# A change to a kernel

A Trainium2 kernel in Tile for eight cores. Each change is traced through the code before it is run; then its result is given, and at the end why.

## The inputs

From the reference program:

~~~python
kernel_name = 'mk_hybrid_d1_jaxref_r8_c53c1b'
~~~

The reference program's inputs, by name, type and shape, before any split over the cores:

~~~text
L0_attn_a_input_tensor: bfloat16 [8, 256, 128]
L0_attn_a_qkv_weight: bfloat16 [384, 128]
L0_attn_a_qkv_bias: bfloat16 [384]
L0_attn_a_out_weight: bfloat16 [128, 128]
L0_attn_a_out_bias: bfloat16 [128]
L0_attn_b_Wkqv: bfloat16 [16, 128, 264]
L0_attn_b_bkqv: bfloat16 [16, 264]
L0_attn_b_Wp: bfloat16 [128, 128]
L0_attn_b_bp: bfloat16 [128]
L0_ffn_router_w: bfloat16 [8, 128]
L0_ffn_router_b: bfloat16 [8]
L0_ffn_gate_w: bfloat16 [8, 512, 128]
L0_ffn_up_w: bfloat16 [8, 512, 128]
L0_ffn_down_w: bfloat16 [8, 128, 512]
~~~

## The kernel

This version passes the check below. Lines that stand in the diff are not repeated here, as marked.

~~~python
import math
from concourse import mybir
# ... lines 3 to 35 stand in the diff
                            pattern=[[1, 128]], channel_multiplier=-1)
def loads(nc, k, ins):
    sb = k.const
    xs = sb.tile([128, 2, 128], BF, name="xs")
    nc.sync.dma_start(out=xs[:], in_=ins["L0_attn_a_input_tensor"][0].rearrange("(t p) d -> p t d", t=2))
    k.xs = [xs[:, t] for t in range(2)]
    k.wqn = sb.tile([128, 3, 128], BF, name="wqn")
    nc.scalar.dma_start(out=k.wqn[:], in_=ins["L0_attn_a_qkv_weight"].rearrange("(a p) d -> p a d", p=128))
    k.row = sb.tile([1, 776], BF, name="row")
    nc.scalar.dma_start(out=k.row[0:1, 0:384], in_=ins["L0_attn_a_qkv_bias"][:].unsqueeze(0))
    nc.scalar.preload_act_table(AF.Exp)
    k.won = sb.tile([128, 128], BF, name="won")
    nc.sync.dma_start(out=k.won[:], in_=ins["L0_attn_a_out_weight"][:, :])
    k.rwn = sb.tile([8, 128], BF, name="rwn")
    nc.sync.dma_start(out=k.rwn[:], in_=ins["L0_ffn_router_w"][:, :])
    k.bqn = sb.tile([16, 128], BF, name="bqn")
    nc.sync.dma_start(out=k.bqn[:], in_=ins["L0_attn_b_bkqv"][:, 128:256])
    k.gT = sb.tile([128, 1, 4096], BF, name="gT")
    nc.sync.dma_start_transpose(out=k.gT[:], in_=ins["L0_ffn_gate_w"].rearrange("e f h -> (e f) h"))
    nc.sync.dma_start(out=k.row[0:1, 384:512], in_=ins["L0_attn_a_out_bias"][:].unsqueeze(0))
    nc.sync.dma_start(out=k.row[0:1, 640:648], in_=ins["L0_ffn_router_b"][:].unsqueeze(0))
    k.kqT = sb.tile([128, 2, 2048], BF, name="kqT")
    nc.sync.dma_start_transpose(out=k.kqT[:], in_=ins["L0_attn_b_Wkqv"].rearrange("h d e -> (h d) e")[:, 0:256])
    k.uT = sb.tile([128, 1, 4096], BF, name="uT")
    nc.sync.dma_start_transpose(out=k.uT[:], in_=ins["L0_ffn_up_w"].rearrange("e f h -> (e f) h"))
    k.dT = sb.tile([128, 4, 1024], BF, name="dT")
    nc.sync.dma_start_transpose(out=k.dT[:], in_=ins["L0_ffn_down_w"].rearrange("e h f -> (e h) f"))
    k.wvb = sb.tile([128, 16, 8], BF, name="wvb")
    nc.sync.dma_start(out=k.wvb[:], in_=ins["L0_attn_b_Wkqv"][:, :, 256:264].rearrange("h d e -> d h e"))
    k.wp = sb.tile([128, 128], BF, name="wp")
    nc.sync.dma_start(out=k.wp[:], in_=ins["L0_attn_b_Wp"][:, :])
# ... lines 67 to 364 stand in the diff
                for t in range(2):
                    cc.wait_inc(cc.sems[t], 16, acquire=[every[t][:]])
                    nc.sync.dma_start(out=out[:, t * 128:(t + 1) * 128, :].rearrange("r p d -> p r d"), in_=every[t][:])
~~~

## The check

Each version is built for the chip and then run in the instruction-level simulator with its race detector on. The run must end, and the outputs must be finite and agree with the reference within bounds. A version can fail by a data race, a semaphore race, a deadlock, NaN or inf, wrong values, a read of memory that it has not written, or a refusal by the build. The simulator fills memory that was never written with NaN and refuses most reads of bytes that still belong to an earlier tile. Tile gives a tile its slot at its first write; tiles of one tag take their slots in the order in which the code first writes them, while other ready work may be reordered; a deadlock over slots is found when the kernel is built.

## Change 1, to the kernel above

~~~diff
--- before.py
+++ after.py
@@ -3,33 +3,174 @@
 import concourse.bass as bass
 AF = mybir.ActivationFunctionType
 ALU = mybir.AluOpType
-AX = mybir.AxisListType
 BF = mybir.dt.bfloat16
 F32 = mybir.dt.float32
+U32 = mybir.dt.uint32
 C8 = ("core_a", "core_b", "hbm")
 EPS = 1e-5
-H = 16
 def input_shard_spec():
     return {"L0_attn_a_input_tensor": (C8, None, None)}
 class K:
     pass
+class Bank:
+    def __init__(self, cls):
+        self.cls, self.users, self.bank, self.t = cls, [], None, None
+    def f(self, n=512):
+        return self.t[:, 0:n]
+    def b(self, n=1024):
+        return self.t[:].bitcast(BF)[:, 0:n]
+class Op:
+    __slots__ = ("alts", "preds", "succ", "prio", "bias", "banks", "new", "start", "end", "eng", "idx", "fn", "up", "nm")
+LAT = {"PE": 196, "ACT": 165, "DVE": 165, "POOL": 165, "IN": 0}
+OWN = {"PE": 64, "ACT": 120, "DVE": 90, "POOL": 90, "IN": 0}
+GAP = {"PE": 0, "ACT": 10, "DVE": 55, "POOL": 60, "IN": 0}
+BANKS = {"sc": (0, 1, 2, 3), "misc": (4, 5), "acc": (6, 7)}
+class Sched:
+    def __init__(self):
+        self.ops, self.lastw, self.readers, self.bias = [], {}, {}, 0
+    def op(self, alts, R, W, after=(), nm=""):
+        o = Op()
+        o.alts, o.bias, o.banks, o.new, o.idx, o.nm = alts, self.bias, [], [], len(self.ops), nm
+        preds = set(after)
+        for k in R:
+            assert k in self.lastw, k
+            preds.add(self.lastw[k])
+            self.readers.setdefault(k, []).append(o)
+        for k in W:
+            if k in self.lastw:
+                preds.add(self.lastw[k])
+            preds.update(self.readers.get(k, ()))
+            self.lastw[k], self.readers[k] = o, []
+        preds.discard(o)
+        for k in list(R) + list(W):
+            v = k if isinstance(k, Bank) else k[0] if isinstance(k, tuple) and isinstance(k[0], Bank) else None
+            if v is not None and v not in o.banks:
+                o.banks.append(v)
+                if not v.users:
+                    o.new.append(v)
+                v.users.append(o)
+        o.preds = sorted(preds, key=lambda p: p.idx)
+        self.ops.append(o)
+        return o
+    def given(self, t, *W):
+        return self.op({"IN": (t, None)}, (), W)
+    def pe(self, cost, R, W, fn, **kw):
+        return self.op({"PE": (cost, fn)}, R, W, **kw)
+    def act(self, cost, R, W, fn, **kw):
+        return self.op({"ACT": (cost, fn)}, R, W, **kw)
+    def dve(self, cost, R, W, fn, **kw):
+        return self.op({"DVE": (cost, fn)}, R, W, **kw)
+    def pool(self, cost, R, W, fn, **kw):
+        return self.op({"POOL": (cost, fn)}, R, W, **kw)
+    def solve(self):
+        ops = self.ops
+        for o in ops:
+            o.succ = []
+        for o in ops:
+            for p in o.preds:
+                p.succ.append(o)
+        for o in reversed(ops):
+            c = min(a[0] for a in o.alts.values())
+            o.up = c + max([s.up + 200 for s in o.succ], default=0)
+            o.prio = o.up + o.bias
+        for o in ops:
+            o.start = None
+        free = dict.fromkeys(LAT, 0)
+        bank_free = [0] * 8
+        holder = [None] * 8
+        left = {o: len(o.preds) for o in ops}
+        ready = [o for o in ops if not o.preds]
+        order = []
+        def avail(v, eng):
+            best = None
+            for b in BANKS[v.cls]:
+                h = holder[b]
+                if h is None:
+                    t = 0
+                elif all(u.start is not None for u in h.users):
+                    t = max(u.end + (OWN if u.eng == eng else LAT)[u.eng] for u in h.users)
+                else:
+                    continue
+                if best is None or t < best[0]:
+                    best = (t, b)
+            return best
+        while ready:
+            cand = []
+            for o in ready:
+                for eng, (cost, _) in o.alts.items():
+                    if eng == "IN":
+                        cand.append((0, eng, o, cost, []))
+                        continue
+                    t = free[eng]
+                    for p in o.preds:
+                        t = max(t, p.end + (OWN if p.eng == eng else LAT)[p.eng])
+                    slots = []
+                    for v in o.new:
+                        a = avail(v, eng)
+                        if a is None:
+                            t = None
+                            break
+                        t = max(t, a[0])
+                        slots.append((v, a[1]))
+                    if t is not None:
+                        cand.append((t, eng, o, cost, slots))
+            assert cand, ("stuck", [o.nm for o in ready])
+            m = {}
+            for c in cand:
+                m[c[1]] = min(m.get(c[1], 1e18), c[0])
+            eng = min(m, key=lambda e: (m[e], e))
+            t, eng, o, cost, slots = max((c for c in cand if c[1] == eng and c[0] <= m[eng] + 80),
+                                         key=lambda c: (c[2].prio, -c[2].idx))
+            o.start, o.end, o.eng, o.fn = t, t + cost, eng, o.alts[eng][1]
+            if eng != "IN":
+                free[eng] = t + cost + GAP[eng]
+            for v, b in slots:
+                v.bank, holder[b] = b, v
+            order.append(o)
+            ready.remove(o)
+            for s in o.succ:
+                left[s] -= 1
+                if not left[s]:
+                    ready.append(s)
+        assert len(order) == len(ops)
+        self.order = sorted(order, key=lambda o: (o.start, o.idx))
+        return max(o.end for o in ops)
+    def emit(self, banks):
+        for o in self.order:
+            for v in o.new:
+                v.t = banks[v.bank]
+            if o.fn:
+                o.fn()
 def consts(nc, k):
     sb = k.const
     k.idb = sb.tile([128, 128], BF, name="idb")
     nc.gpsimd.memset(k.idb[:], 1.0)
     nc.gpsimd.affine_select(out=k.idb[:], in_=k.idb[:], compare_op=ALU.is_equal, fill=0.0, base=0,
                             pattern=[[-1, 128]], channel_multiplier=1)
+    k.wrm = sb.tile([128, 512], BF, name="wrm")
+    nc.vector.memset(k.wrm[:], 0.5)
     k.half = sb.tile([128, 2], F32, name="half")
     nc.gpsimd.memset(k.half[:], -0.5)
     k.wqk = sb.tile([128, 2, 16, 32], BF, name="wqk")
-    nc.vector.memset(k.wqk[:].rearrange("p a h j -> p (a h j)").bitcast(mybir.dt.uint32), 0)
+    nc.vector.memset(k.wqk[:].rearrange("p a h j -> p (a h j)").bitcast(U32), 0)
+    k.bqp = sb.tile([1, 16, 32], BF, name="bqp")
+    nc.vector.memset(k.bqp[:], 0.0)
+    k.ones = sb.tile([1, 128], BF, name="ones")
+    nc.vector.memset(k.ones[:], 1.0)
+    k.va = []
+    for n in range(4):
+        v = sb.tile([128, 16, 9], BF, name="va%d" % n)
+        nc.vector.memset(v[:, :, 8:9], 1.0)
+        k.va.append(v)
+def consts2(nc, k):
+    sb = k.const
     k.idf = sb.tile([128, 128], F32, name="idf")
     nc.gpsimd.tensor_copy(k.idf[:], k.idb[:])
-    k.ones = sb.tile([1, 128], BF, name="ones")
-    nc.gpsimd.memset(k.ones[:], 1.0)
-    k.iota8 = sb.tile([128, 8], F32, name="iota8")
+    k.idh = sb.tile([128, 128], BF, name="idh")
+    nc.gpsimd.tensor_scalar(k.idh[:], k.idb[:], 0.5, None, ALU.mult)
+    k.iota = sb.tile([128, 2, 8], U32, name="iota")
     for e in range(8):
-        nc.gpsimd.memset(k.iota8[:, e:e + 1], float(e))
+        nc.gpsimd.memset(k.iota[:, :, e:e + 1], e)
     k.cmask = sb.tile([128, 128], BF, name="cmask")
     nc.gpsimd.memset(k.cmask[:], 1.0)
     nc.gpsimd.affine_select(out=k.cmask[:], in_=k.cmask[:], compare_op=ALU.is_ge, fill=0.0, base=0,
@@ -67,298 +208,371 @@
     nc.sync.dma_start(out=k.row[0:1, 512:640], in_=ins["L0_attn_b_bp"][:].unsqueeze(0))
     nc.sync.dma_start(out=k.row[0:1, 648:776].rearrange("p (h e) -> p h e", h=16),
                       in_=ins["L0_attn_b_bkqv"][:, 256:264].unsqueeze(0))
-def prep(nc, k):
-    sb, ps = k.const, k.ps_misc
-    pt = ps.tile([128, 1024], BF, name="pt", tag="misc")
-    for a in range(3):
-        nc.tensor.transpose(pt[:, a * 128:(a + 1) * 128], k.wqn[:, a], k.idb[:])
-    nc.vector.tensor_copy(k.wqk[:, :, :, 0:8], pt[:, 0:256].rearrange("p (a h j) -> p a h j", a=2, j=8))
-    k.wv = sb.tile([128, 128], BF, name="wv")
-    nc.scalar.copy(k.wv[:], pt[:, 256:384])
-    k.bqp = sb.tile([1, 16, 32], BF, name="bqp")
-    nc.gpsimd.memset(k.bqp[:], 0.0)
-    nc.gpsimd.tensor_copy(k.bqp[:, :, 0:8], k.row[0:1, 0:128].rearrange("p (h j) -> p h j", j=8))
-    pb = ps.tile([128, 512], F32, name="pb", tag="misc")
-    for g in range(4):
-        nc.tensor.matmul(pb[:, g:g + 1], lhsT=k.bqp[0:1, 4 * g:4 * g + 4, :].rearrange("p a b -> p (a b)"),
-                         rhs=k.ones[0:1, 0:1], start=True, stop=True)
-    k.bq = sb.tile([128, 4], F32, name="bq")
-    nc.vector.tensor_copy(k.bq[:], pb[:, 0:4])
-def prep_late(nc, k):
-    sb, ps = k.const, k.ps_misc
-    pt = ps.tile([128, 1024], BF, name="pt2", tag="misc")
-    nc.tensor.transpose(pt[:, 0:128], k.won[:], k.idb[:])
-    nc.tensor.transpose(pt[:, 128:136], k.rwn[:], k.idb[0:8, 0:8])
-    nc.tensor.transpose(pt[:, 136:152], k.bqn[:], k.idb[0:16, 0:16])
-    k.late = sb.tile([128, 152], BF, name="late")
-    nc.vector.tensor_copy(k.late[:], pt[:, 0:152])
-    k.woT, k.rwT, k.bqbT = k.late[:, 0:128], k.late[:, 128:136], k.late[:, 136:152]
-def prep_b(nc, k):
-    sb = k.const
-    k.M = sb.tile([128, 16, 128], BF, name="M")
-    for r in range(4):
-        pm = k.ps_sc.tile([128, 512], F32, name="pm", tag="sc")
-        for j in range(4):
-            h = 4 * r + j
-            nc.tensor.matmul(pm[:, j * 128:(j + 1) * 128], lhsT=k.kqT[:, 1, h * 128:(h + 1) * 128],
-                             rhs=k.kqT[:, 0, h * 128:(h + 1) * 128], start=True, stop=True)
-        nc.scalar.copy(k.M[:, 4 * r:4 * r + 4].rearrange("p a b -> p (a b)"), pm[:])
-    pc = k.ps_sc.tile([128, 512], F32, name="pc", tag="sc")
-    for h in range(16):
-        nc.tensor.matmul(pc[:, h:h + 1], lhsT=k.kqT[:, 0, h * 128:(h + 1) * 128], rhs=k.bqbT[:, h:h + 1],
-                         start=True, stop=True)
-    k.cb = sb.tile([128, 16], BF, name="cb")
-    nc.scalar.copy(k.cb[:], pc[:, 0:16])
-def ln_T(nc, k, x, nm, lo=False):
-    wk = k.work
-    st = wk.tile([128, 6], F32, name="st" + nm)
-    mv = wk.tile([128, 2], F32, name="mv" + nm)
-    rs = wk.tile([128, 1], F32, name="rs" + nm)
-    dt = F32 if lo else BF
-    xn = wk.tile([128, 128], dt, name=("xnf" if lo else "xn") + nm)
-    nc.vector.bn_stats(st[:], x)
-    nc.vector.bn_aggr(mv[:], st[:])
-    nc.vector.tensor_scalar(rs[:], mv[:, 1:2], EPS, None, ALU.add)
-    nc.gpsimd.tensor_tensor(rs[:], rs[:], k.half[:, 0:1], ALU.pow)
-    nc.vector.tensor_scalar(xn[:], x, mv[:, 0:1], rs[:], ALU.subtract, ALU.mult)
-    pt = k.ps_misc.tile([128, 512 if lo else 1024], dt, name="ptx", tag="misc")
-    nc.tensor.transpose(pt[:, 0:128], xn[:], (k.idf if lo else k.idb)[:])
-    xT = wk.tile([128, 128], BF, name="xT" + nm)
-    nc.vector.tensor_copy(xT[:], pt[:, 0:128])
-    if not lo:
-        return xT
-    xl = wk.tile([128, 128], BF, name="xl" + nm)
-    nc.vector.tensor_tensor(xl[:], pt[:, 0:128], xT[:], ALU.subtract)
-    return xT, xl
-def attn_tail(nc, k, po, wT, brow, x, xout, nm):
-    wk = k.work
-    pp = k.ps_misc.tile([128, 512], F32, name="pp", tag="misc")
-    rc = wk.tile([128, 16, 1], F32, name="rc" + nm)
-    nc.vector.reciprocal(rc[:], po[:, :, 8:9])
-    on = wk.tile([128, 128], BF, name="on" + nm)
-    nc.vector.tensor_tensor(on[:].rearrange("p (h j) -> p h j", j=8), po[:, :, 0:8],
-                            rc[:].to_broadcast([128, 16, 8]), ALU.mult)
-    pt = k.ps_misc.tile([128, 1024], BF, name="pto", tag="misc")
-    nc.tensor.transpose(pt[:, 0:128], on[:], k.idb[:])
-    oT = wk.tile([128, 128], BF, name="oT" + nm)
-    nc.vector.tensor_copy(oT[:], pt[:, 0:128])
-    nc.tensor.matmul(pp[:, 0:128], lhsT=k.ones[0:1, 0:128], rhs=brow, start=True, stop=False)
-    nc.tensor.matmul(pp[:, 0:128], lhsT=oT[:], rhs=wT, start=False, stop=True)
-    nc.vector.tensor_tensor(xout, pp[:, 0:128], x, ALU.add)
-def values(nc, k, xT, wv, brow, nm):
-    va = k.work.tile([128, 16, 9], BF, name="va" + nm)
-    nc.gpsimd.memset(va[:, :, 8:9], 1.0)
-    pv = k.ps_misc.tile([128, 512], F32, name="pv", tag="misc")
-    nc.tensor.matmul(pv[:, 0:128], lhsT=k.ones[0:1, 0:128], rhs=brow, start=True, stop=False)
-    nc.tensor.matmul(pv[:, 0:128], lhsT=xT[:], rhs=wv, start=False, stop=True)
-    nc.vector.tensor_copy(va[:, :, 0:8], pv[:, 0:128].rearrange("p (h j) -> p h j", j=8))
-    return va
-class AttnA:
-    def __init__(self, nc, k, x, xout):
-        self.nc, self.k, self.x, self.xout = nc, k, x, xout
-        wk = k.work
-        xT = [ln_T(nc, k, x[t], "a%d" % t) for t in range(2)]
-        prep(nc, k)
-        self.q, self.k_ = [], []
-        for t in range(2):
-            for a, lst in ((0, self.q), (1, self.k_)):
-                pq = k.ps_sc.tile([128, 512], F32, name="pq", tag="sc")
-                for g in range(4):
-                    nc.tensor.matmul(pq[:, g * 128:(g + 1) * 128],
-                                     lhsT=k.wqk[:, a, 4 * g:4 * g + 4, :].rearrange("p a b -> p (a b)"),
-                                     rhs=xT[t][:], start=True, stop=True)
-                dst = wk.tile([128, 4, 128], BF, name="qk%d%d" % (a, t))
-                if a == 0:
-                    nc.vector.tensor_tensor(dst[:], pq[:].rearrange("p (g n) -> p g n", g=4),
-                                            k.bq[:].unsqueeze(2).to_broadcast([128, 4, 128]), ALU.add)
-                else:
-                    nc.scalar.copy(dst[:].rearrange("p g n -> p (g n)"), pq[:])
-                lst.append(dst)
-        self.va = [values(nc, k, xT[t], k.wv[:], k.row[0:1, 256:384], "a%d" % t) for t in range(2)]
-    def tile(self, qt):
-        nc, k = self.nc, self.k
-        po = k.ps_acc.tile([128, 16, 9], F32, name="po", tag="acc")
+def warm(nc, k, t, n):
+    for _ in range(n):
+        nc.tensor.matmul(t[:], lhsT=k.idb[:], rhs=k.wrm[:], start=True, stop=True)
+class Net:
+    def __init__(self, nc, k, s):
+        self.nc, self.k, self.s = nc, k, s
+    def tile(self, shape, dt, name):
+        return self.k.work.tile(shape, dt, name=name)
+    def prep(self):
+        nc, k, s = self.nc, self.k, self.s
+        k.wv = self.tile([128, 128], BF, "wv")
+        k.bq = self.tile([128, 4], F32, "bq")
+        k.late = self.tile([128, 152], BF, "late")
+        k.woT, k.rwT, k.bqbT = k.late[:, 0:128], k.late[:, 128:136], k.late[:, 136:152]
+        pt = Bank("misc")
+        def tr():
+            for a in range(3):
+                nc.tensor.transpose(pt.b()[:, a * 128:(a + 1) * 128], k.wqn[:, a], k.idb[:])
+        s.pe(200, ["wqn"], [pt], tr)
+        s.dve(330, [pt], ["wqk"], lambda: nc.vector.tensor_copy(
+            k.wqk[:, :, :, 0:8], pt.b()[:, 0:256].rearrange("p (a h j) -> p a h j", a=2, j=8)))
+        s.act(158, [pt], ["wv"], lambda: nc.scalar.copy(k.wv[:], pt.b()[:, 256:384]))
+        s.pool(200, ["row0"], ["bqp"], lambda: nc.gpsimd.tensor_copy(
+            k.bqp[:, :, 0:8], k.row[0:1, 0:128].rearrange("p (h j) -> p h j", j=8)))
+        pb = Bank("misc")
+        def bias():
+            for g in range(4):
+                nc.tensor.matmul(pb.f()[:, g:g + 1], lhsT=k.bqp[0:1, 4 * g:4 * g + 4, :].rearrange("p a b -> p (a b)"),
+                                 rhs=k.ones[0:1, 0:1], start=True, stop=True)
+        s.pe(110, ["bqp"], [pb], bias)
+        s.dve(70, [pb], ["bq"], lambda: nc.vector.tensor_copy(k.bq[:], pb.f(4)))
+    def prep_late(self):
+        nc, k, s = self.nc, self.k, self.s
+        pt = Bank("misc")
+        def tr():
+            nc.tensor.transpose(pt.b()[:, 0:128], k.won[:], k.idb[:])
+            nc.tensor.transpose(pt.b()[:, 128:136], k.rwn[:], k.idb[0:8, 0:8])
+            nc.tensor.transpose(pt.b()[:, 136:152], k.bqn[:], k.idb[0:16, 0:16])
+        s.pe(130, ["late0"], [pt], tr)
+        s.dve(150, [pt], ["late"], lambda: nc.vector.tensor_copy(k.late[:], pt.b()[:, 0:152]))
+    def prep_b(self):
+        nc, k, s = self.nc, self.k, self.s
+        k.M = self.tile([128, 16, 128], BF, "M")
+        k.cb = self.tile([128, 16], F32, "cb")
+        def unit(r):
+            pm = Bank("sc")
+            def mm():
+                for j in range(4):
+                    h = 4 * r + j
+                    nc.tensor.matmul(pm.f()[:, j * 128:(j + 1) * 128], lhsT=k.kqT[:, 1, h * 128:(h + 1) * 128],
+                                     rhs=k.kqT[:, 0, h * 128:(h + 1) * 128], start=True, stop=True)
+            s.pe(264, ["kqT"], [pm], mm)
+            dst = k.M[:, 4 * r:4 * r + 4].rearrange("p a b -> p (a b)")
+            s.op({"ACT": (478, lambda: nc.scalar.copy(dst, pm.f())),
+                  "DVE": (602, lambda: nc.vector.tensor_copy(dst, pm.f()))}, [pm], [("M", r)])
+        for r in range(4):
+            unit(r)
+        pc = Bank("sc")
+        def mm():
+            for h in range(16):
+                nc.tensor.matmul(pc.f()[:, h:h + 1], lhsT=k.kqT[:, 0, h * 128:(h + 1) * 128], rhs=k.bqbT[:, h:h + 1],
+                                 start=True, stop=True)
+        s.pe(420, ["kqT", "late"], [pc], mm)
+        s.dve(75, [pc], ["cb"], lambda: nc.vector.tensor_copy(k.cb[:], pc.f(16)))
+    def ln(self, x, xk, nm, lo=False):
+        nc, k, s = self.nc, self.k, self.s
+        dt = F32 if lo else BF
+        st, mv, rs = self.tile([128, 6], F32, "st" + nm), self.tile([128, 2], F32, "mv" + nm), self.tile([128, 1], F32, "rs" + nm)
+        xn = self.tile([128, 128], dt, "xn" + nm)
+        xT = self.tile([128, 128], BF, "xT" + nm)
+        s.dve(195, [xk], ["st" + nm], lambda: nc.vector.bn_stats(st[:], x))
+        s.dve(75, ["st" + nm], ["mv" + nm], lambda: nc.vector.bn_aggr(mv[:], st[:]))
+        s.pool(505, ["mv" + nm], ["rs" + nm], lambda: nc.gpsimd.scalar_tensor_tensor(
+            rs[:], mv[:, 1:2], EPS, k.half[:, 0:1], ALU.add, ALU.pow))
+        s.dve(200, [xk, "rs" + nm], ["xn" + nm], lambda: nc.vector.tensor_scalar(
+            xn[:], x, mv[:, 0:1], rs[:], ALU.subtract, ALU.mult))
+        pt = Bank("misc")
+        v = (lambda: pt.f(128)) if lo else (lambda: pt.b(128))
+        s.pe(220 if lo else 66, ["xn" + nm], [pt], lambda: nc.tensor.transpose(v(), xn[:], (k.idf if lo else k.idb)[:]))
+        alts = {"DVE": (202 if lo else 131, lambda: nc.vector.tensor_copy(xT[:], v()))}
+        if not lo:
+            alts["ACT"] = (158, lambda: nc.scalar.copy(xT[:], v()))
+        s.op(alts, [pt], ["xT" + nm])
+        if not lo:
+            return xT
+        xl = self.tile([128, 128], BF, "xl" + nm)
+        s.dve(202, [pt, "xT" + nm], ["xl" + nm], lambda: nc.vector.tensor_tensor(xl[:], v(), xT[:], ALU.subtract))
+        return xT, xl
+    def tail(self, po, n, wT, wk, brow, x, xk, xout, ok, nm):
+        nc, k, s = self.nc, self.k, self.s
+        rc, on, oT = self.k.rc[nm], self.tile([128, 128], BF, "on" + nm), self.tile([128, 128], BF, "oT" + nm)
+        keys = [(po, i) for i in range(n)]
+        pv = lambda: po.f(144).rearrange("p (h j) -> p h j", j=9)
+        s.dve(75, keys, ["rc" + nm], lambda: nc.vector.reciprocal(rc, pv()[:, :, 8:9]))
+        s.dve(215, keys + ["rc" + nm], ["on" + nm], lambda: nc.vector.tensor_tensor(
+            on[:].rearrange("p (h j) -> p h j", j=8), pv()[:, :, 0:8], rc.to_broadcast([128, 16, 8]), ALU.mult))
+        pt, pp = Bank("misc"), Bank("misc")
+        s.pe(66, ["on" + nm], [pt], lambda: nc.tensor.transpose(pt.b(128), on[:], k.idb[:]))
+        s.op({"DVE": (131, lambda: nc.vector.tensor_copy(oT[:], pt.b(128))),
+              "ACT": (158, lambda: nc.scalar.copy(oT[:], pt.b(128)))}, [pt], ["oT" + nm])
+        def mm():
+            nc.tensor.matmul(pp.f(128), lhsT=k.ones[0:1, 0:128], rhs=brow, start=True, stop=False)
+            nc.tensor.matmul(pp.f(128), lhsT=oT[:], rhs=wT, start=False, stop=True)
+        s.pe(132, ["oT" + nm] + wk, [pp], mm)
+        s.dve(202, [pp, xk], [ok], lambda: nc.vector.tensor_tensor(xout, pp.f(128), x, ALU.add))
+    def values(self, xT, xk, wv, wk, brow, va, vk):
+        nc, k, s = self.nc, self.k, self.s
+        pv = Bank("misc")
+        def mm():
+            nc.tensor.matmul(pv.f(128), lhsT=k.ones[0:1, 0:128], rhs=brow, start=True, stop=False)
+            nc.tensor.matmul(pv.f(128), lhsT=xT[:], rhs=wv, start=False, stop=True)
+        s.pe(132, [xk] + wk, [pv], mm)
+        src = lambda: pv.f(128).rearrange("p (h j) -> p h j", j=8)
+        s.op({"DVE": (202, lambda: nc.vector.tensor_copy(va[:, :, 0:8], src())),
+              "ACT": (158, lambda: nc.scalar.copy(va[:, :, 0:8], src()))}, [pv], [vk])
+    def a_proj(self, a, t):
+        nc, k, s = self.nc, self.k, self.s
+        xT = self.axT[t]
+        pq = Bank("sc")
+        def mm():
+            for g in range(4):
+                nc.tensor.matmul(pq.f()[:, g * 128:(g + 1) * 128],
+                                 lhsT=k.wqk[:, a, 4 * g:4 * g + 4, :].rearrange("p a b -> p (a b)"),
+                                 rhs=xT[:], start=True, stop=True)
+        s.pe(264, ["wqk", "xTa%d" % t], [pq], mm)
+        dst = self.tile([128, 4, 128], BF, "qk%d%d" % (a, t))
+        self.qk[a][t] = dst
+        if a == 0:
+            s.dve(602, [pq, "bq"], ["qk0%d" % t], lambda: nc.vector.tensor_tensor(
+                dst[:], pq.f().rearrange("p (g n) -> p g n", g=4), k.bq[:].unsqueeze(2).to_broadcast([128, 4, 128]), ALU.add))
+        else:
+            s.act(478, [pq], ["qk1%d" % t], lambda: nc.scalar.copy(dst[:].rearrange("p g n -> p (g n)"), pq.f()))
+    def a_tile(self, qt):
+        nc, k, s = self.nc, self.k, self.s
+        po = Bank("acc")
+        self.apo[qt] = po
         sc = 1.0 / math.sqrt(8.0)
-        for gp in range(2):
-            for i in range(4):
-                r = slice(32 * i, 32 * i + 8)
-                S = k.ps_sc.tile([128, 2, 2, 128], F32, name="S", tag="sc")
+        q, kk = self.qk
+        def unit(gp, i2):
+            S = [Bank("sc") for _ in range(2)]
+            P = [self.tile([128, 2, 2, 128], BF, "P%d%d%d%d" % (qt, gp, i2, d)) for d in range(2)]
+            def mm():
                 for a in range(2):
                     for kt in range(2):
-                        nc.tensor.matmul(S[:, a, kt], lhsT=self.k_[kt][r, 2 * gp + a, :], rhs=self.q[qt][r, 2 * gp + a, :],
-                                         start=True, stop=True, tile_position=(32 * i, 0))
-                P = k.work.tile([128, 2, 2, 128], BF, name="P", tag="P", bufs=4)
-                nc.scalar.activation(P[:].rearrange("p a b c -> p (a b c)"), S[:].rearrange("p a b c -> p (a b c)"),
-                                     AF.Exp, scale=sc)
+                        for d in range(2):
+                            i = 2 * i2 + d
+                            r = slice(32 * i, 32 * i + 8)
+                            nc.tensor.matmul(S[d].f()[:, (2 * a + kt) * 128:(2 * a + kt + 1) * 128],
+                                             lhsT=kk[kt][r, 2 * gp + a, :], rhs=q[qt][r, 2 * gp + a, :],
+                                             start=True, stop=True, tile_position=(32 * i, 0))
+            s.pe(400, ["qk0%d" % qt, "qk10", "qk11"], S, mm)
+            for d in range(2):
+                self.a_exp.append(s.act(478, [S[d]], [("P", P[d].name)], lambda d=d: nc.scalar.activation(
+                    P[d][:].rearrange("p a b c -> p (a b c)"), S[d].f(), AF.Exp, scale=sc)))
+            def pv(d):
                 for a in range(2):
-                    h = 4 * (2 * gp + a) + i
+                    h = 4 * (2 * gp + a) + 2 * i2 + d
                     for kt in range(2):
-                        nc.tensor.matmul(po[:, h, :], lhsT=P[:, a, kt, :], rhs=self.va[kt][:, h, :],
+                        nc.tensor.matmul(po.f()[:, h * 9:h * 9 + 9], lhsT=P[d][:, a, kt, :], rhs=k.va[kt][:, h, :],
                                          start=kt == 0, stop=kt == 1)
-        self.po = po
-    def tail(self, qt):
-        k = self.k
-        attn_tail(self.nc, k, self.po, k.woT, k.row[0:1, 384:512], self.x[qt], self.xout[qt], "a%d" % qt)
-class AttnB:
-    def __init__(self, nc, k, x, xout):
-        self.nc, self.k, self.x, self.xout = nc, k, x, xout
-        self.xT, self.va, self.y, self.st = ([None, None] for _ in range(4))
-    def front(self, t):
-        nc, k = self.nc, self.k
-        xT = self.xT[t] = ln_T(nc, k, self.x[t], "b%d" % t)
-        y = self.y[t] = k.work.tile([128, 16, 128], BF, name="y%d" % t)
+            for d in range(2):
+                s.pe(110, [("P", P[d].name), "vaa0", "vaa1"], [(po, 4 * gp + 2 * i2 + d)], lambda d=d: pv(d))
+        for gp in range(2):
+            for i2 in range(2):
+                unit(gp, i2)
+    def b_front(self, t):
+        nc, k, s = self.nc, self.k, self.s
+        nm = "b%d" % t
+        xT = self.bxT[t] = self.ln(self.res[1][t], "r1%d" % t, nm)
+        y = self.y[t] = self.tile([128, 16, 128], BF, "y%d" % t)
+        def unit(r):
+            py = Bank("sc")
+            def mm():
+                for j in range(4):
+                    nc.tensor.matmul(py.f()[:, j * 128:(j + 1) * 128], lhsT=k.M[:, 4 * r + j], rhs=xT[:], start=True, stop=True)
+            s.pe(264, [("M", r), "xT" + nm], [py], mm)
+            def onact():
+                for j in range(4):
+                    nc.scalar.activation(y[:, 4 * r + j], py.f()[:, j * 128:(j + 1) * 128], AF.Identity,
+                                         bias=k.cb[:, 4 * r + j:4 * r + j + 1])
+            s.op({"DVE": (602, lambda: nc.vector.tensor_tensor(
+                y[:, 4 * r:4 * r + 4], py.f().rearrange("p (a b) -> p a b", a=4),
+                k.cb[:, 4 * r:4 * r + 4].unsqueeze(2).to_broadcast([128, 4, 128]), ALU.add)),
+                "ACT": (680, onact)}, [py, "cb"], [("y", t, r)])
         for r in range(4):
-            py = k.ps_sc.tile([128, 512], F32, name="py", tag="sc")
+            unit(r)
+        self.values(xT, "xT" + nm, k.wvb[:].rearrange("p h e -> p (h e)"), ["wvb"], k.row[0:1, 648:776], k.va[2 + t], "vab%d" % t)
+    def b_tile(self, qt):
+        nc, k, s = self.nc, self.k, self.s
+        po = Bank("acc")
+        self.bpo[qt] = po
+        sc = 1.0 / math.sqrt(128.0)
+        def unit(r):
+            P = [None, None]
+            def score(kt):
+                S = Bank("sc")
+                p = P[kt] = self.tile([128, 4, 128], BF, "Pb%d%d%d" % (qt, r, kt))
+                s.pe(264, ["xTb%d" % kt, ("y", qt, r)], [S], lambda: nc.tensor.matmul(
+                    S.f(), lhsT=self.bxT[kt][:], rhs=self.y[qt][:, 4 * r:4 * r + 4].rearrange("p a b -> p (a b)"),
+                    start=True, stop=True))
+                self.b_exp.append(s.act(478, [S], [("P", p.name)], lambda: nc.scalar.activation(
+                    p[:].rearrange("p a b -> p (a b)"), S.f(), AF.Exp, scale=sc), after=self.b_after))
+                if kt == qt:
+                    s.op({"DVE": (335, lambda: nc.vector.tensor_tensor(
+                        p[:], p[:], k.cmask[:].unsqueeze(1).to_broadcast([128, 4, 128]), ALU.mult)),
+                        "POOL": (579, lambda: nc.gpsimd.affine_select(
+                            out=p[:], in_=p[:], compare_op=ALU.is_ge, fill=0.0, base=0,
+                            pattern=[[0, 4], [1, 128]], channel_multiplier=-1))}, [("P", p.name)], [("P", p.name)])
+            for kt in reversed(range(qt + 1)):
+                score(kt)
+            def pv():
+                for j in range(4):
+                    h = 4 * r + j
+                    for kt in range(qt + 1):
+                        nc.tensor.matmul(po.f()[:, h * 9:h * 9 + 9], lhsT=P[kt][:, j], rhs=k.va[2 + kt][:, h, :],
+                                         start=kt == 0, stop=kt == qt)
+            s.pe(110 * (qt + 1), [("P", P[kt].name) for kt in range(qt + 1)] + ["vab%d" % kt for kt in range(qt + 1)],
+                 [(po, r)], pv)
+        for r in range(4):
+            unit(r)
+    def f_front(self, n, t, x, xk):
+        nc, k, s = self.nc, self.k, self.s
+        nm = "f%d%d" % (n, t)
+        xT, xl = self.ln(x, xk, nm, lo=True)
+        self.fxT[n][t] = xT
+        pl = Bank("misc")
+        def mm():
+            nc.tensor.matmul(pl.f(8), lhsT=k.ones[0:1, 0:128], rhs=k.row[0:1, 640:648], start=True, stop=False)
+            nc.tensor.matmul(pl.f(8), lhsT=xT[:], rhs=k.rwT, start=False, stop=False)
+            nc.tensor.matmul(pl.f(8), lhsT=xl[:], rhs=k.rwT, start=False, stop=True)
+        s.pe(90, ["xT" + nm, "xl" + nm, "late", "row1"], [pl], mm)
+        m8, ix = self.tile([128, 8], F32, "m8" + nm), self.tile([128, 8], U32, "ix" + nm)
+        lg, sh, th = self.tile([128, 8], F32, "lg" + nm), self.tile([128, 1], F32, "sh" + nm), self.tile([128, 8], F32, "th" + nm)
+        m, wc = self.tile([128, 3, 8], F32, "m" + nm), self.tile([128, 8], BF, "wc" + nm)
+        s.dve(75, [pl], ["lg" + nm], lambda: nc.vector.tensor_copy(lg[:], pl.f(8)))
+        s.dve(75, ["lg" + nm], ["m8" + nm], lambda: nc.vector.max(m8[:], lg[:]))
+        s.dve(140, ["m8" + nm], ["sh" + nm], lambda: nc.vector.tensor_scalar(
+            sh[:], m8[:, 0:1], m8[:, 1:2], -0.5, ALU.add, ALU.mult))
+        s.act(70, ["sh" + nm, "lg" + nm], ["th" + nm], lambda: nc.scalar.activation(th[:], lg[:], AF.Tanh, bias=sh[:]))
+        s.dve(75, ["m8" + nm, "lg" + nm], ["ix" + nm], lambda: nc.vector.max_index(ix[:], m8[:], lg[:]))
+        s.dve(80, ["ix" + nm], ["m" + nm], lambda: nc.vector.tensor_tensor(
+            m[:, 0:2], k.iota[:], ix[:, 0:2].unsqueeze(2).to_broadcast([128, 2, 8]), ALU.is_equal))
+        s.dve(75, ["m" + nm], ["n" + nm], lambda: nc.vector.tensor_tensor(m[:, 2], m[:, 0], m[:, 1], ALU.add))
+        s.dve(80, ["n" + nm, "th" + nm], ["wc" + nm], lambda: nc.vector.scalar_tensor_tensor(
+            wc[:], th[:], 1.0, m[:, 2], ALU.add, ALU.mult))
+        xw = self.xw[n][t] = self.tile([128, 8, 128], BF, "xw" + nm)
+        def half(hf):
+            pw = Bank("misc")
+            def mm():
+                for j in range(4):
+                    e = 4 * hf + j
+                    nc.tensor.matmul(pw.f()[:, j * 128:(j + 1) * 128], lhsT=wc[:, e:e + 1].to_broadcast([128, 128]),
+                                     rhs=k.idh[:], start=True, stop=True)
+            s.pe(264, ["wc" + nm], [pw], mm)
+            s.dve(602, [pw, "xT" + nm], [("xw" + nm, hf)], lambda: nc.vector.tensor_tensor(
+                xw[:, 4 * hf:4 * hf + 4], pw.f().rearrange("p (a b) -> p a b", a=4),
+                xT[:].unsqueeze(1).to_broadcast([128, 4, 128]), ALU.mult))
+        for hf in range(2):
+            half(hf)
+    def f_tile(self, n, t, x, xk, xout, ok, after, pool=()):
+        nc, k, s = self.nc, self.k, self.s
+        nm = "f%d%d" % (n, t)
+        acc = Bank("acc")
+        xT, xw = self.fxT[n][t], self.xw[n][t]
+        def unit(e):
+            G, U = Bank("sc"), Bank("sc")
+            sg = self.tile([128, 512], BF, "sg%s%d" % (nm, e))
+            hh = self.tile([128, 512], BF, "hh%s%d" % (nm, e))
+            def up(dst, w, r):
+                for j in range(4):
+                    c = e * 512 + j * 128
+                    nc.tensor.matmul(dst.f()[:, j * 128:(j + 1) * 128], lhsT=w[:, 0, c:c + 128], rhs=r, start=True, stop=True)
+            g = s.pe(264, ["gT", "xT" + nm], [G], lambda: up(G, k.gT, xT[:]))
+            self.silu.append(s.act(478, [G], [("sg", nm, e)], lambda: nc.scalar.activation(sg[:], G.f(), AF.Silu), after=after))
+            s.pe(264, ["uT", ("xw" + nm, e // 4)], [U], lambda: up(U, k.uT, xw[:, e]), after=[g])
+            if e in pool:
+                ub = self.tile([128, 512], BF, "ub%s%d" % (nm, e))
+                s.act(478, [U], [("ub", nm, e)], lambda: nc.scalar.copy(ub[:], U.f()))
+                s.pool(1107, [("sg", nm, e), ("ub", nm, e)], [("hh", nm, e)],
+                       lambda: nc.gpsimd.tensor_tensor(hh[:], sg[:], ub[:], ALU.mult))
+            else:
+                s.dve(602, [("sg", nm, e), U], [("hh", nm, e)], lambda: nc.vector.tensor_tensor(hh[:], sg[:], U.f(), ALU.mult))
+            return hh
+        hs = [unit(e) for e in range(8)]
+        order = [e for e in range(8) if e not in pool] + [e for e in range(8) if e in pool]
+        order = list(range(8))
+        def down(e):
             for j in range(4):
-                nc.tensor.matmul(py[:, j * 128:(j + 1) * 128], lhsT=k.M[:, 4 * r + j], rhs=xT[:], start=True, stop=True)
-            dst = y[:, 4 * r:4 * r + 4].rearrange("p a b -> p (a b)")
-            nc.vector.tensor_copy(dst, py[:])
-        va = values(nc, k, xT, k.wvb[:].rearrange("p h e -> p (h e)"), k.row[0:1, 648:776], "b%d" % t)
-        pe = k.ps_misc.tile([128, 512], F32, name="pe", tag="misc")
-        nc.tensor.matmul(pe[:, 0:16], lhsT=xT[:], rhs=k.cb[:], start=True, stop=True)
-        eb = k.work.tile([128, 16, 1], F32, name="eb%d" % t)
-        self.st[t] = pe, eb, va
-        self.va[t] = k.work.tile([128, 16, 9], BF, name="vb%d" % t)
-    def front2(self, t):
-        nc, k = self.nc, self.k
-        pe, eb, va = self.st[t]
-        nc.scalar.activation(eb[:].rearrange("p h o -> p (h o)"), pe[:, 0:16], AF.Exp, scale=1.0 / math.sqrt(128.0))
-        nc.vector.tensor_tensor(self.va[t][:], va[:], eb[:].to_broadcast([128, 16, 9]), ALU.mult)
-    def tile(self, qt):
-        nc, k = self.nc, self.k
-        po = k.ps_acc.tile([128, 16, 9], F32, name="po", tag="acc")
-        sc = 1.0 / math.sqrt(128.0)
-        for r in range(4):
-            P = []
-            for kt in range(qt + 1):
-                S = k.ps_sc.tile([128, 512], F32, name="Sb", tag="sc")
-                nc.tensor.matmul(S[:], lhsT=self.xT[kt][:], rhs=self.y[qt][:, 4 * r:4 * r + 4].rearrange("p a b -> p (a b)"),
-                                 start=True, stop=True)
-                p = k.work.tile([128, 4, 128], BF, name="Pb", tag="Pb", bufs=6)
-                nc.scalar.activation(p[:].rearrange("p a b -> p (a b)"), S[:], AF.Exp, scale=sc)
-                if kt == qt:
-                    if r % 2:
-                        nc.vector.tensor_tensor(p[:], p[:], k.cmask[:].unsqueeze(1).to_broadcast([128, 4, 128]), ALU.mult)
-                    else:
-                        nc.gpsimd.affine_select(out=p[:], in_=p[:], compare_op=ALU.is_ge, fill=0.0, base=0,
-                                                pattern=[[0, 4], [1, 128]], channel_multiplier=-1)
-                P.append(p)
-            for j in range(4):
-                h = 4 * r + j
-                for kt in range(qt + 1):
-                    nc.tensor.matmul(po[:, h, :], lhsT=P[kt][:, j], rhs=self.va[kt][:, h, :], start=kt == 0, stop=kt == qt)
-        self.po = po
-    def tail(self, qt):
-        k = self.k
-        attn_tail(self.nc, k, self.po, k.wp[:], k.row[0:1, 512:640], self.x[qt], self.xout[qt], "b%d" % qt)
-class Ffn:
-    def __init__(self, nc, k, x, xout, nm):
-        self.nc, self.k, self.x, self.xout, self.nm = nc, k, x, xout, nm
-        self.xT, self.xw = [None, None], [None, None]
-    def front(self, t):
-        nc, k, wk, nm = self.nc, self.k, self.k.work, "f%d" % t
-        xT, xl = ln_T(nc, k, self.x[t], nm, lo=True)
-        self.xT[t] = xT
-        pl = k.ps_misc.tile([128, 512], F32, name="pl", tag="misc")
-        nc.tensor.matmul(pl[:, 0:8], lhsT=k.ones[0:1, 0:128], rhs=k.row[0:1, 640:648], start=True, stop=False)
-        nc.tensor.matmul(pl[:, 0:8], lhsT=xT[:], rhs=k.rwT, start=False, stop=False)
-        nc.tensor.matmul(pl[:, 0:8], lhsT=xl[:], rhs=k.rwT, start=False, stop=True)
-        lg = wk.tile([128, 8], F32, name="lg" + nm)
-        m8 = wk.tile([128, 8], F32, name="m8" + nm)
-        ix = wk.tile([128, 8], mybir.dt.uint32, name="ix" + nm)
-        ixf = wk.tile([128, 2], F32, name="ixf" + nm)
-        d = wk.tile([128, 2], F32, name="d" + nm)
-        m = wk.tile([128, 4, 8], F32, name="m" + nm)
-        wc = wk.tile([128, 8], BF, name="wc" + nm)
-        nc.vector.tensor_copy(lg[:], pl[:, 0:8])
-        nc.vector.max(m8[:], lg[:])
-        nc.vector.tensor_tensor(d[:, 0:1], m8[:, 0:1], m8[:, 1:2], ALU.subtract)
-        nc.vector.max_index(ix[:], m8[:], lg[:])
-        nc.vector.tensor_copy(ixf[:], ix[:, 0:2])
-        for j in range(2):
-            nc.vector.tensor_scalar(m[:, j], k.iota8[:], ixf[:, j:j + 1], 0.5, ALU.is_equal, ALU.mult)
-        nc.vector.tensor_tensor(m[:, 2], m[:, 0], m[:, 1], ALU.add)
-        nc.vector.tensor_tensor(m[:, 3], m[:, 0], m[:, 1], ALU.subtract)
-        self.r = d, m, wc, xT, nm
-    def front2(self, t):
-        nc, k, wk = self.nc, self.k, self.k.work
-        d, m, wc, xT, nm = self.r
-        nc.scalar.activation(d[:, 1:2], d[:, 0:1], AF.Tanh, scale=0.5)
-        nc.vector.scalar_tensor_tensor(wc[:], m[:, 3], d[:, 1:2], m[:, 2], ALU.mult, ALU.add)
-        xw = self.xw[t] = wk.tile([128, 8, 128], BF, name="xw" + nm)
-        for hf in range(2):
-            pw = k.ps_sc.tile([128, 4, 128], F32, name="pw", tag="sc")
-            for j in range(4):
-                e = 4 * hf + j
-                nc.tensor.matmul(pw[:, j], lhsT=wc[:, e:e + 1].to_broadcast([128, 128]), rhs=k.idb[:], start=True, stop=True)
-            nc.vector.tensor_tensor(xw[:, 4 * hf:4 * hf + 4], pw[:], xT[:].unsqueeze(1).to_broadcast([128, 4, 128]), ALU.mult)
-    def tile(self, t):
-        nc, k, wk = self.nc, self.k, self.k.work
-        acc = k.ps_acc.tile([128, 128], F32, name="acc", tag="acc")
-        for e in range(8):
-            G = k.ps_sc.tile([128, 512], F32, name="G", tag="sc")
-            U = k.ps_sc.tile([128, 512], F32, name="U", tag="sc")
-            for j in range(4):
-                c = e * 512 + j * 128
-                nc.tensor.matmul(G[:, j * 128:(j + 1) * 128], lhsT=k.gT[:, 0, c:c + 128], rhs=self.xT[t][:], start=True, stop=True)
-            for j in range(4):
-                c = e * 512 + j * 128
-                nc.tensor.matmul(U[:, j * 128:(j + 1) * 128], lhsT=k.uT[:, 0, c:c + 128], rhs=self.xw[t][:, e], start=True, stop=True)
-            sg = wk.tile([128, 512], BF, name="sg", tag="sg", bufs=3)
-            nc.scalar.activation(sg[:], G[:], AF.Silu)
-            hh = wk.tile([128, 512], BF, name="hh", tag="hh", bufs=3)
-            nc.vector.tensor_tensor(hh[:], sg[:], U[:], ALU.mult)
-            for j in range(4):
-                nc.tensor.matmul(acc[:], lhsT=hh[:, j * 128:(j + 1) * 128], rhs=k.dT[:, j, e * 128:(e + 1) * 128],
-                                 start=e == 0 and j == 0, stop=e == 7 and j == 3)
-        nc.vector.tensor_tensor(self.xout[t], acc[:], self.x[t], ALU.add)
+                nc.tensor.matmul(acc.f(128), lhsT=hs[e][:, j * 128:(j + 1) * 128], rhs=k.dT[:, j, e * 128:(e + 1) * 128],
+                                 start=e == order[0] and j == 0, stop=e == order[-1] and j == 3)
+        for e in order:
+            s.pe(264, [("hh", nm, e), "dT"], [acc], lambda e=e: down(e))
+        s.dve(202, [acc, xk], [ok], lambda: nc.vector.tensor_tensor(xout, acc.f(128), x, ALU.add))
+    def build(self, res, xo):
+        nc, k, s = self.nc, self.k, self.s
+        self.res = res
+        self.axT, self.bxT, self.y, self.apo, self.bpo = ([None, None] for _ in range(5))
+        self.qk = [[None, None], [None, None]]
+        self.fxT, self.xw = ([[None, None], [None, None]] for _ in range(2))
+        self.a_exp, self.b_exp, self.silu = [], [], []
+        k.rcs = self.tile([128, 4, 16], F32, "rcs")
+        k.rc = {n: k.rcs[:, i].unsqueeze(2) for i, n in enumerate(("a0", "a1", "b0", "b1"))}
+        for t, ks in ((2500, ["xs0", "xs1"]), (3200, ["wqn", "row0"]), (3900, ["late0"]), (8100, ["gT", "row1"]),
+                      (12800, ["kqT"]), (16700, ["uT"]), (20600, ["dT"]), (22500, ["wvb", "wp"])):
+            s.given(t, *ks)
+        lead = 6000
+        s.bias = lead
+        for t in range(2):
+            self.axT[t] = self.ln(k.xs[t], "xs%d" % t, "a%d" % t)
+        self.prep()
+        for t in range(2):
+            self.a_proj(1, t)
+            self.a_proj(0, t)
+            self.values(self.axT[t], "xTa%d" % t, k.wv[:], ["wv"], k.row[0:1, 256:384], k.va[t], "vaa%d" % t)
+        self.prep_late()
+        for t in range(2):
+            s.bias = lead * (1 - t)
+            self.a_tile(t)
+            self.tail(self.apo[t], 8, k.woT, ["late", "row1"], k.row[0:1, 384:512], k.xs[t], "xs%d" % t, res[0][t], "r0%d" % t, "a%d" % t)
+        s.bias = 0
+        self.prep_b()
+        for n in range(2):
+            xi, ik = res[2 * n], "r%d" % (2 * n)
+            xd, dk = ((res[1], "r1"), (xo, "xo"))[n]
+            last = (self.a_exp, self.b_exp)[n]
+            s.bias = 0
+            sw = s.act(1283, [], ["silu%d" % n], lambda: nc.scalar.preload_act_table(AF.Silu), after=last)
+            for t in range(2):
+                s.bias = lead * (1 - t)
+                self.f_front(n, t, xi[t], ik + str(t))
+                self.f_tile(n, t, xi[t], ik + str(t), xd[t], dk + str(t), [sw], pool=(2, 5))
+            if n == 0:
+                s.bias = 0
+                sw = s.act(1283, [], ["exp"], lambda: nc.scalar.preload_act_table(AF.Exp), after=self.silu)
+                self.b_after = [sw]
+                for t in range(2):
+                    s.bias = lead * (1 - t)
+                    self.b_front(t)
+                for t in range(2):
+                    s.bias = lead * (1 - t)
+                    self.b_tile(t)
+                    self.tail(self.bpo[t], 4, k.wp[:], ["wp"], k.row[0:1, 512:640], res[1][t], "r1%d" % t,
+                              res[2][t], "r2%d" % t, "b%d" % t)
 def kernel(tc, ins, outs):
     nc = tc.nc
     out = outs[0]
     k = K()
-    ET = mybir.EngineType
     with tc.sbuf_pool(name="const", bufs=1) as k.const, tc.sbuf_pool(name="work", bufs=1) as k.work, \
-            tc.psum_pool(name="pss", bufs=4) as k.ps_sc, tc.psum_pool(name="psm", bufs=2) as k.ps_misc, \
-            tc.psum_pool(name="psa", bufs=2) as k.ps_acc:
+            tc.psum_pool(name="ps", bufs=1) as ps:
+        banks = [ps.tile([128, 512], F32, name="bank%d" % b) for b in range(8)]
         res = []
         for n in range(3):
             tl = [k.const.tile([128, 128], F32, name="x%d%d" % (n, t)) for t in range(2)]
             res.append([tl[0][:], tl[1][:]])
         xo = [k.const.tile([128, 128], BF, name="xo%d" % t) for t in range(2)]
-        with tc.manual_schedule(engines={ET.Activation, ET.Pool}):
+        every = [k.const.tile([128, 8, 128], BF, name="every%d" % t) for t in range(2)]
+        with tc.manual_schedule():
             loads(nc, k, ins)
             consts(nc, k)
-            A = AttnA(nc, k, k.xs, res[0])
-            F1 = Ffn(nc, k, res[0], res[1], "f")
-            B = AttnB(nc, k, res[1], res[2])
-            F2 = Ffn(nc, k, res[2], [xo[0][:], xo[1][:]], "g")
-            prep_late(nc, k)
-            A.tile(0)
-            A.tail(0)
-            F1.front(0)
-            A.tile(1)
-            prep_b(nc, k)
-            F1.front2(0)
-            A.tail(1)
-            F1.front(1)
-            F1.tile(0)
-            F1.front2(1)
-            B.front(0)
-            F1.tile(1)
-            B.front(1)
-            B.front2(0)
-            B.tile(0)
-            B.front2(1)
-            B.tail(0)
-            F2.front(0)
-            B.tile(1)
-            F2.front2(0)
-            B.tail(1)
-            F2.front(1)
-            F2.tile(0)
-            F2.front2(1)
-            F2.tile(1)
-            every = [k.const.tile([128, 8, 128], BF, name="every%d" % t) for t in range(2)]
+            warm(nc, k, banks[7], 7)
+            consts2(nc, k)
+            s = Sched()
+            Net(nc, k, s).build(res, [xo[0][:], xo[1][:]])
+            s.solve()
+            s.emit(banks)
             with tc.collective(replica_groups=[list(range(8))], shared_outs=[every[0][:], every[1][:]], sems=2) as cc:
                 for t in range(2):
                     cc.remote_dma_broadcast_einops(every[t][:], xo[t][:], remote_sem=cc.sems[t], repeat="R p f -> S p R f")
~~~

### Trace

1. Hunks in order.
 - Header: adds `Bank`, `Op`, and `Sched`, a build-time list scheduler. `BANKS` gives "sc" banks 0-3, "misc" 4-5 and "acc" 6-7.
 - `consts`: adds `wrm`, `bqp` and `va[0..3]`. `consts2`: `idh`, uint32 `iota`.
 - `warm`: seven matmuls into `banks[7]`.
 - `Net` replaces `AttnA`, `AttnB`, `Ffn`. Work tiles get unique names and PSUM goes through `Bank` objects.
 - `a_tile`: one PE op now writes two score banks from two row tiles.
 - `b_front`: the bias `cb` is added to `y` instead of scaling the values.
 - `f_front`: tanh weights through `sh`. `f_tile`: experts 2 and 5 multiply on Pool.
 - `kernel`: eight persistent one-bank PSUM tiles, `every` moved up, manual schedule for all engines.

2. Does emission order respect the declared dependencies? A candidate's `t` is at least `p.end + ...` for each pred, and `self.order` sorts by `(start, idx)`. Real costs are positive, so a consumer starts later than its producer. Inputs are `IN` ops with start 0 and no `fn`, and the real DMAs are traced before by `loads`. Tile adds the semaphores from the tile accesses. `("xw", hf)` is written by `half`, and `e // 4` selects 0 or 1, so those keys match. `bqbT` is a view of `late`, and the `pc` op lists `"late"`.

3. Is the work space large? Unique tiles: P 16 x 1 KiB, Pb 12 x 1 KiB, sg and hh 32 x 1 KiB each, ub 8 x 1 KiB, y 8 KiB, xw 8 KiB, M 4 KiB, qk 4 KiB. The four transposed weights take 32 KiB and `every` 4 KiB. That is roughly 160 KiB plus some 20 of small tiles, against about 208 usable. It leaves more than 5 KiB.

4. Operand rules. Pool ops touch only SBUF, among others `rs`, `mv`, `half`, `idb`, `sg`, `ub`, `p`. The Pool product uses `ub`, an SBUF copy of `U`. Bf16 transposes go to `bitcast(BF)` of a bank, with even counts (128, 8, 16) and even starts, so each pair is one aligned word. ACT and DVE only read those regions. `cb` is F32 `[128,16]`, used as a `[128,1]` bias. Nothing illegal appears here.

5. Written bits in the shared banks. `po` holds 16 heads of 9 columns. `pv` finishes both `kt` of one head before the next head's `start`, so a cleared bit never hits an open group. `acc` holds one group, opened at `e == order[0] and j == 0`, and its ops chain through the key `[acc]`. Interleaved matmuls use other banks.

6. Arithmetic. `sh = -(m0+m1)/2`, so tanh at the top expert is tanh((m0-m1)/2). `(th+1)*m[:,2]` times 0.5 from `idh` gives the two-way softmax. In attention B, the x_k·cb term of S = x_k·(Mx_q + cb) gives, after the scaled Exp, the old Exp factor. Both agree with the old form.

7. Can a bank be used before `v.bank` is set? `o.new` is given only to the first-created user, and the keys `(po, i)` do not order the PV ops. In `a_tile` the exps have equal `prio`, so `-c[2].idx` picks d=0 first, and the acc banks are free at that time. In `b_tile`, r=0 gets its `y` first: on ACT it ends at t+680, against t+264+602 = t+866 for r=1 on DVE. The order looks preserved on this estimate, though no line forces it. This stays a lesser risk.

8. Do the two banks of one op get different numbers? In `a_tile`, `S = [Bank("sc") for _ in range(2)]` and `s.pe(400, [...], S, mm)`. In `op` both have empty `users`, so `o.new = [S0, S1]`. In `solve`:
 `for v in o.new: a = avail(v, eng) ... slots.append((v, a[1]))`.
 `avail` reads only `BANKS[v.cls]`, `holder`, and the users' times. None of these changes between the two calls, because `holder[b] = b, v` comes after the candidate is chosen.

9. Run it for unit (gp=0, i2=0). Suppose the earliest free bank is 0. S0: `best = (t, 0)`, so slot (S0, 0). S1: the same holder and the same times give `best = (t, 0)`, so slot (S1, 0). Then `S0.bank = 0, holder[0] = S0`, followed by `S1.bank = 0, holder[0] = S1`. The class is the same and the minimum is deterministic, so whichever bank wins, both calls return it. The middle unit (gp=0, i2=1) and the last (gp=1, i2=1, qt=1) follow the same path. All eight such ops alias their two banks. `emit` sets both `v.t` to one tile.

10. What does `mm` then do? For a=0, kt=0: d=0 is i=0, `r = slice(0, 8)`, `tile_position=(0, 0)`, output columns 0:128. Then d=1 is i=1, `r = slice(32, 40)`, `tile_position=(32, 0)`, output columns 0:128 of the same bank. The pair repeats at 128, 256 and 384. These are two TensorE writes from different row tiles into one bank and the same bytes, back to back, with no other engine between them. Does queue order close this? The Trainium skill's PSUM page says different row tiles may not access one PSUM bank at the same time and that software must synchronise them; measured, they raise PSUM_COLLISION at 4 or more fp32 columns. Here there are 128. Tile leaves two TensorE instructions with queue order only, which does not cover row tiles. In the code before, each row tile `i` had its own `S` tile, and a slot came back only after its exp.

11. Values, if the writes did land in order: d=1 overwrites d=0, both exps read the scores of row tile i = 2*i2+1, and every head of row tile i = 2*i2 gets the wrong probabilities. They are finite, so this would be a wrong-value fault at the comparison, if the scores are large enough to matter. No NaN arises, as all 512 columns are written.

12. Remaining places. `warm` on bank 7 precedes the `acc` users on the same PE queue with full-array matmuls at one tile position. The `every` tiles are fully written before the output DMA by the same collective scheme, and the waits are unchanged. `ln`, `tail`, `values` and `f_tile` ops each introduce one bank, so the aliasing is confined to `a_tile`.

13. Weighing. The certain fault is the repeated slot choice in `avail` for `a_tile`. Its first consequence is unordered writes of row tiles (0,0) and (32,0) into one PSUM bank, met during the run and before any output comparison. Wrong values for half of attention A's heads rank second, as the outcome if the detector takes PE order as enough. The missing order in step 7 is only possible. The forecast is a failure reported as a PSUM bank conflict or data race.

Verdict before the run: it fails with a data race (chance of passing: 6 in 100).

### Result

The version was refused by the build.

~~~text
ValueError: I-399: Engine Pool is invalid for TensorScalarPtr instruction. Must be DVE. A scalar_tensor_tensor runs only on the Vector engine (DVE), and the compiler refuses the program. Use nc.vector.scalar_tensor_tensor
~~~

## Trying a fix

The message refuses a `scalar_tensor_tensor` on Pool: the instruction runs only on DVE. One printed call puts it there, the `s.pool(505, ...)` op of `ln`, which fuses `mv[:, 1:2] + EPS` with the power by `k.half` for every layer norm. The change set it off by merging a DVE add and a Pool `tensor_tensor` power. The other call, for `wc`, is already on `nc.vector`. A repair has to give the same value with legal instructions. Splitting it into two scheduled ops, joined by the key `"rs" + nm`, restores the pair that passed and leaves the power on Pool. Steps 8 to 10 found a separate fault: `a_tile` gets one bank for both `S` objects. `avail` has to skip banks already in `slots`, so that row tiles write different banks.

~~~diff
--- before.py
+++ after.py
@@ -82,7 +82,9 @@
         ready = [o for o in ops if not o.preds]
         order = []
-        def avail(v, eng):
+        def avail(v, eng, taken):
             best = None
             for b in BANKS[v.cls]:
+                if b in taken:
+                    continue
                 h = holder[b]
                 if h is None:
@@ -107,5 +109,5 @@
                     slots = []
                     for v in o.new:
-                        a = avail(v, eng)
+                        a = avail(v, eng, [b for _, b in slots])
                         if a is None:
                             t = None
@@ -281,6 +283,6 @@
         s.dve(195, [xk], ["st" + nm], lambda: nc.vector.bn_stats(st[:], x))
         s.dve(75, ["st" + nm], ["mv" + nm], lambda: nc.vector.bn_aggr(mv[:], st[:]))
-        s.pool(505, ["mv" + nm], ["rs" + nm], lambda: nc.gpsimd.scalar_tensor_tensor(
-            rs[:], mv[:, 1:2], EPS, k.half[:, 0:1], ALU.add, ALU.pow))
+        s.dve(75, ["mv" + nm], ["rs" + nm], lambda: nc.vector.tensor_scalar(rs[:], mv[:, 1:2], EPS, None, ALU.add))
+        s.pool(505, ["rs" + nm], ["rs" + nm], lambda: nc.gpsimd.tensor_tensor(rs[:], rs[:], k.half[:, 0:1], ALU.pow))
         s.dve(200, [xk, "rs" + nm], ["xn" + nm], lambda: nc.vector.tensor_scalar(
             xn[:], x, mv[:, 0:1], rs[:], ALU.subtract, ALU.mult))
~~~

Both layer-norm instructions ran on these engines before, and the shared key orders add, power and normalisation. The two score banks of one op now differ, which ends the unordered row-tile writes and the overwritten scores. No SBUF or PSUM is added. The risk is in the list schedule: the estimates shift, so a `stuck` assertion or an unset `v.t` from step 7 could show, as could another illegal Pool form such as the `idh` scaling. None looks likely. Chance of passing: 73 in 100.

The patched version passed the check.

The run confirms that the build accepts the split and that the patched version meets the check; it was not run on a chip. The patch cures the refusal and gives up only the fused add and power: one more DVE instruction per layer norm, with the power still on Pool. The `taken` hunk was not tested alone, so no run shows what the shared bank would have done. The order that step 7 leaves unforced still rests on the cost estimates.

## Why change 1 failed

The deciding rule comes from the message: a scalar_tensor_tensor runs only on the Vector engine. The refusal depends on neither values nor order. Before the change, the add was a `tensor_scalar` on Vector and only the power, a plain `tensor_tensor`, ran on Pool.

The second fault, not run by itself, falls under the rule that step 10 takes from the Trainium skill's PSUM page. Before the change, separate `S` tiles for the row tiles protected these lines.

On a chip. The build refuses this version, so no program exists and nothing reaches a chip.

The trace in hindsight. Step 4 went wrong. It listed `rs`, `mv` and `half` as SBUF operands of Pool and closed with "Nothing illegal appears here". It checked where the operands lie and never asked whether Pool accepts the instruction itself. The diff removes a `tensor_scalar` on Vector and a `tensor_tensor` power on Pool and puts one fused Pool call in their place, while the scalar_tensor_tensor for `wc` stays on `nc.vector`. That was the place to stop. Step 1 did not list this move at all.

Step 13 then ranked a run-time fault first, although a build refusal precedes any run.

The aliasing of steps 8 and 9 is well supported by the code, but the build refused the version before it could run. The patched version lacks it, since `avail(v, eng, taken)` skips banks already chosen for the same op.

To carry over. When a change puts another kind of instruction on Pool, by fusing two or in any other way, check that Pool accepts that instruction kind, apart from where its operands lie; a scalar_tensor_tensor belongs on the Vector engine.
